# A change to a kernel

A Trainium2 kernel in raw Bass. Each change is traced through the code before it is run; then its result is given, and at the end why.

## The inputs

From the reference program:

~~~python
kernel_name = 'mk_perceiver_d2_seqx_r4_ac04f2'
~~~

The reference program's inputs, by name, type and shape:

~~~text
x: float32 [128, 32, 256]
ctx_1024: float32 [128, 257, 256]
L0_xattn_Wq: float32 [256, 256]
L0_xattn_bq: float32 [256]
L0_xattn_Wk: float32 [256, 256]
L0_xattn_bk: float32 [256]
L0_xattn_Wv: float32 [256, 256]
L0_xattn_bv: float32 [256]
L0_attn_qkv_w: float32 [768, 256]
L0_attn_qkv_b: float32 [768]
L0_attn_o_w: float32 [256, 256]
L0_attn_o_b: float32 [256]
L0_ffn_w_gate: float32 [1024, 256]
L0_ffn_w_up: float32 [1024, 256]
L0_ffn_w_down: float32 [256, 1024]
L1_xattn_w_q: float32 [256, 256]
L1_xattn_w_kv: float32 [512, 256]
L1_xattn_w_out: float32 [256, 256]
L1_xattn_b_out: float32 [256]
L1_attn_W_Q: float32 [16, 64, 256]
L1_attn_b_Q: float32 [16, 64]
L1_attn_W_K: float32 [16, 64, 256]
L1_attn_b_K: float32 [16, 64]
L1_attn_W_V: float32 [16, 64, 256]
L1_attn_b_V: float32 [16, 64]
L1_attn_W_O: float32 [16, 256, 64]
L1_attn_b_O: float32 [256]
L1_ffn_gate_w: float32 [8, 256]
L1_ffn_w1: float32 [8, 256, 256]
L1_ffn_b1: float32 [8, 256]
L1_ffn_w2: float32 [8, 256, 256]
L1_ffn_b2: float32 [8, 256]
L1_ffn_w3: float32 [8, 256, 256]
L1_ffn_b3: float32 [8, 256]
L1_ffn_sw1: float32 [512, 256]
L1_ffn_sw2: float32 [512, 256]
L1_ffn_sw3: float32 [256, 512]
~~~

## The kernel

This version passes the check below. Parts that the changes do not touch are left out, as marked.

~~~python
from contextlib import ExitStack
import concourse.bass as bass
from concourse import mybir
F32 = mybir.dt.float32
F16 = mybir.dt.float16
BF16 = mybir.dt.bfloat16
U32 = mybir.dt.uint32
ALU = mybir.AluOpType
ACT = mybir.ActivationFunctionType
X = mybir.AxisListType.X
P = 128
D = 256
C = D // P
SEQ = 32
# ... lines 15 to 86 left out
STEPS = {
    "xattn": dict(
        tensor="xt_ps1 q0_ps qbk_ps s1_ps pt1_ps a1_ps y1_ps".split(),
        scalar="xt1_f q0_hi q0_hi exps1 pt1_f a1_f".split(),
        vector="ln_var1 xn1 q0_lo q0_lo exp_bias1 p1_last x_1".split(),
        gpsimd="ln_rstd1 biased1".split()),
    "selfattn": dict(
        tensor="xt_ps2 qk_ps v_ps self_s self_pt o2_ps self_y".split(),
        scalar="xt2_f qe_act v2_f self_p pt2_f sel2_act sel2_act".split(),
        vector="ln_var2 xn2 qk_f qe self_shift p2_norm sel2 sel2".split(),
        gpsimd="ln_rstd2 biased2".split()),
    "ffn": dict(
        tensor="xq_ps gate_ps gate_ps up_ps up_ps".split(),
        scalar="xqt tanh tanh".split(),
        vector="ln_var3 xq hq".split(),
        gpsimd=["ln_rstd3"]),
    "ffn_out": dict(
        tensor="hq_ps ffn_y".split(),
        scalar=["hqt"]),
    "lattn": dict(
        tensor="v4_ps xt_ps4 v4_ps q4_ps v4_ps v4_ps vl_ps k4_ps k4_ps k4_ps k4_ps".split() + ["s4_ps"] * UNITS + "l4_ps st4_ps st4_ps".split()
        + each("o4_ps st4_ps", UNITS - 2) + "o4_ps o4_ps y4_ps".split(),
        scalar="v4_f xt4_f v4_f v4_f v4_f vl_f vl_f vl_f vl_f q4_h k4_h k4_h k4_h k4_h l4_exp".split() + ["p4"] * UNITS + ["sel_act"],
        vector="ln_var4 xn4 qbd4 qbd4 qbd4 qbd4 k4_f k4_f k4_f k4_f".split() + ["s4_max"] * UNITS + ["om4"] * UNITS + "sel x_4".split(),
        gpsimd="ln_rstd4 biased4".split()),
    "attn": dict(
        tensor="xt_ps5 qk5_ps qk5_ps".split() + each("qk5_ps self5_s", 2) + "self5_s self5_s v5_ps self5_pt".split(),
        scalar="xt5_hi self5_p v5_f pt5_f".split(),
        vector="ln_var5 xn5 xt5_lo".split() + each("qk5_f", GROUPS) + "self5_shift p5_norm".split(),
        gpsimd="ln_rstd5".split()),
    "attn_out": dict(
        tensor="o5_ps self5_y".split(),
        scalar="o5_hi o5_hi".split(),
        vector="o5_lo o5_lo x_5".split(),
        gpsimd=["biased5"]),
    "gate": dict(
        tensor="xt_ps6 gate6_ps sh_ps rank_ps z_ps".split(),
        scalar="xt6_hi exps6 tanh6 xs_row xs_row h_hi".split(),
        vector="ln_var6 xn6 xt6_lo exp_bias6 top_w chosen sh_f h_lo pair_at base".split(),
        gpsimd=["ln_rstd6"]),
    "rows_in": dict(tensor=["xt_ps7"], scalar=["xt7"], vector=["held7"]),
    "expert_in": dict(
        tensor="u1_ps u3_ps".split(),
        scalar=["tanh7"],
        vector="v7 h7 w7".split()),
    "expert_out": dict(
        tensor="ht_ps x2_ps".split(),
        scalar=["ht7"],
        vector="x2 pair7 y7".split()),
    "ctx_t": dict(scalar=["tp_hi"] * NB, gpsimd=["tp_lo"] * NB),
}
WHERE = {}
for _stage, _engines in STEPS.items():
    for _engine, _names in _engines.items():
        for _name in dict.fromkeys(_names):
            assert _name not in WHERE
            WHERE[_name] = (_stage, _engine, [i + 1 for i, n in enumerate(_names) if n == _name], len(_names))
VECTOR_CHAIN = {1: 32, 2: 13, 5: 6, 6: 16}
LANE_SIGNALS = ("x_in", "stored", "l_in", "n_in", "t_in0_", "t_in1_", "xs_out", "xs_free", "y_free", "e_in", "y_out") + tuple(f"vector_chain{part}_" for part in VECTOR_CHAIN) + tuple(
    f"{stage}_{engine}" for stage in STEPS for engine in STEPS[stage])
SETUP_SIGNALS = ["const_in", "ffn_in", "pool_set", "ffn_abs", "ffn_sum", "dve_setup", "w_in", "w_hi", "w_split", "lane_0_over", "first_over", "w_raw0", "w_raw1", "w2_hi", "w2_lo", "row_ps", "row_3", "experts_in", "expert_b_in", "rows_held", "pe_goes", "wqk_ps", "wqk", "spare_in", "plan", "planned", "rows_given", "may_load", "rows_going", "out_pair", "out_sum"] + [
    f"pairs_in{k}" for k in range(OUT_SLOTS)] + [f"out_done{k}" for k in range(OUT_SLOTS)] + [
    f"{n}{lane}" for n in LANE_SIGNALS for lane in range(LANES)]
ORDER = {
    "first": dict(
        tensor=("ooyoyyooyooyooyyooooyooyoooyooyooooyoyooyooooooyyooyyoooyo"),
        scalar=("oyoyyoyoyoooooyooooyoooyyoyooyoyyooooyooyyooo"),
        vector=("yyyyoyooooooyyyyyoyyoooyyyoyyoyooooyoooyooyoyyyyooyyooyyyyoyoyyyooyyyyooyyooyyooooyoyyyyyyo"),
        gpsimd=("yoyoyoyooyo"),
        sync=("yyyyyyyyooo"),
    ),
    "between": dict(
        tensor=("oooyooooooooooooooooooooooyooyyooyyyyooyyooyoooooo"),
        scalar=("oooooooooooooooooyyooyyoyooyoooyyoyyoyoyoyy"),
        vector=("oyyyyyooooooooooooooooooooooyyoyoyooyoyoyyoyoyyyyooooyooooooyy"),
        gpsimd=("yoooooo"),
        sync=("ooo"),
    ),
    "second": dict(
        tensor=("ooyyyoyoyyyyyoyoyo"),
        scalar=("ooyooyooooyy"),
        vector=("yyyyooyoyoooooyyoooyooyooooyyoooyyooyoooooooo"),
        gpsimd=("yoooo"),
        sync=("o"),
    ),
    "third": dict(
        tensor=("yooyo"),
        scalar=("oyo"),
        vector=("yyyoooo"),
        gpsimd=("oo"),
        sync=("o"),
    ),
}
def total(trip, n, k):
    t, ahead = trip
    return t * n + (ahead * n + k)
def interleave(order, engine, older, older_trip, younger, younger_trip):
    steps = {"o": older(engine, older_trip), "y": younger(engine, younger_trip)}
    for c in order:
        next(steps[c])
    for rest in steps.values():
        assert not [0 for _ in rest]
def previous(trip):
    return trip[0], trip[1] - 1
def following(trip):
    return trip[0], trip[1] + 1
def alone(steps):
    for _ in steps:
        pass
def in_turns(first, second):
    for _ in first:
        next(second)
    for _ in second:
        pass
def carve(memory, at, words, dt=F32):
    a = memory[:, at:at + words]
    return a if dt == F32 else a.bitcast(dt)
def build(nc, x_in, ctx_t, ctx_n, ctx_l, weights, ffn, experts, expert_b, consts, biases, rows, mid, sorted_rows, pair_rows, out):
    ctx = ExitStack()
    with ctx:
        def sb(name, shape, dt):
            return ctx.enter_context(nc.sbuf_tensor(name, shape, dt))
        def sem(name):
            return ctx.enter_context(nc.semaphore(name))
        cst = sb("cst", [P, C_COLS], F32)
        bias = sb("bias", [P, B_COLS], F32)
        row_bias = sb("row_bias", [P, 4, D], F32)
        ident16 = sb("ident16", [P, P], F16)
        identb = sb("identb", [P, P], BF16)
        causal_b = sb("causal_b", [P, SEQ], BF16)
        ones = sb("ones", [P, P], F32)
        quad32 = sb("quad32", [P, NB], F32)
        ones32 = sb("ones32", [P, NB, SEQ], F32)
        qk_bias = sb("qk_bias", [P, 5], F32)
        before_b = sb("before_b", [P, P], BF16)
        ones_b = sb("ones_b", [P, P], BF16)
        spare_row = sb("spare_row", [P, ROW], F32)
        next_row = sb("next_row", [P, EXPERTS], F32)
        plan_f = sb("plan_f", [P, 4, EXPERTS], F32)
# ... lines 226 to 269 left out
        psum = ctx.enter_context(nc.psum_tensor("ps", [P, 8, 512], F32))
        def lane_buffers(k):
            def own(name, shape, dt):
                return sb(f"{name}_{k}", shape, dt)
            return dict(
# ... lines 275 to 277 left out
                op=own("op", [P, C, P], F32), last_cols=own("last_cols", [P, P], F32), neg_max=own("neg_max", [P, UNITS, 2], F16),
# ... lines 279 to 290 left out
            def did(name):
                stage, engine, _, per_tile = WHERE[name]
                k = reached.get((stage, engine), 0)
                assert STEPS[stage][engine][k] == name, (stage, engine, k, name)
                reached[stage, engine] = (k + 1) % per_tile
                return s[f"{stage}_{engine}{lane}"], 1
            return at, did
        def product(pe, dst, pairs):
            n = len(pairs)
            last = None
            for i, ((lh, ll), (rh, rl)) in enumerate(pairs):
                for j, (a, b) in enumerate([(lh, rh), (lh, rl), (ll, rh)]):
                    last = pe.matmul(dst, a, b, start=i == 0 and j == 0, stop=i == n - 1 and j == 2)
            return last
        def by_feature(pe, dst, weight, act, chunks):
            for i, oc in enumerate(chunks):
                for kc in range(C):
                    last = pe.matmul(dst[:, i * P:(i + 1) * P], weight[:, kc, oc * P:(oc + 1) * P], act[:, kc], start=(kc == 0), stop=(kc == 1))
            return last
        def by_feature_pair(pe, dst, weight, act, chunks):
            for i, oc in enumerate(chunks):
                last = product(pe, dst[:, i * P:(i + 1) * P], [((weight[0][:, kc, oc * P:(oc + 1) * P], weight[1][:, kc, oc * P:(oc + 1) * P]),
                                                                (act[0][:, kc], act[1][:, kc])) for kc in range(C)])
            return last
        def by_token(pe, dst, weight, act, k=C):
            for kc in range(k):
                last = pe.matmul(dst, act[:, kc], weight[:, kc], start=(kc == 0), stop=(kc == k - 1))
            return last
        def first_half(lane):
            me = own[lane]
            x0, x, xn, xt, bn, mv, var_eps, rstd = me["x0"], me["x"], me["xn"], me["xt"], me["bn"], me["mv"], me["var_eps"], me["rstd"]
            qk_f, q0, op, last_cols, neg_max, small, waited = me["qk_f"], me["q0"], me["op"], me["last_cols"], me["neg_max"], me["small"], me["waited"]
# ... lines 323 to 347 left out
            om4 = carve(arena, 1536, 512).rearrange("p (r c b q) -> p r c b q", r=2, c=C, b=NB)
            pt4 = carve(arena, 2048, 1024).rearrange("p (c i m n) -> p c i m n", c=C, i=2, m=2)
            kp = carve(arena, 3076, 2056).rearrange("p (c b m) -> p c b m", c=C, b=NB)
# ... lines 351 to 356 left out
            recip = carve(arena, 7948, 128).rearrange("p (c n) -> p c n", c=C)
# ... lines 358 to 421 left out
            def tensor1(pe, t):
                def need(name, n=1):
                    pe.wait_ge(*at(t, name, n))
# ... lines 425 to 469 left out
                for j in range(2):
                    pe.matmul(ps[:, 2 + j, 0:D], identb[:, :], causal_b[:, :].unsqueeze(1).to_broadcast([P, 8, SEQ]), start=True, stop=False)
# ... lines 472 to 512 left out
            def tensor2(pe, t):
                def need(name, n=1):
                    pe.wait_ge(*at(t, name, n))
                def keys_to_values(b):
                    if b >= 2:
                        need("v4_f", b - 1)
                    for m in range(2):
                        last = product(pe, ps[:, 2 + b % 2, m * D:(m + 1) * D], [
                            ((ctx_tp[:, 0, kc, b, m * P:(m + 1) * P], ctx_tp[:, 1, kc, b, m * P:(m + 1) * P]),
                             (xkv[0][:, kc, D:2 * D], xkv[1][:, kc, D:2 * D])) for kc in range(C)])
                    last.then_inc(*did("v4_ps"))
                    yield
                def last_value():
                    for kc in range(C):
                        for a, r in ((0, 0), (0, 1), (1, 0)):
                            for b in range(NB):
                                last = pe.matmul(ps[SEQ * b:SEQ * (b + 1), 0, 0:D], ctx_tp[:, a, kc, b, KEYS - 1:KEYS].to_broadcast([P, SEQ]),
                                                 xkv[r][:, kc, D:2 * D], start=(kc == 0 and a == 0 and r == 0), stop=(kc == 1 and a == 1))
                    last.then_inc(*did("vl_ps"))
                    yield
                def keys(b):
                    if b == 0:
                        need("vl_f", NB)
                        need("qbd4", 4)
                    elif b == 1:
                        need("v4_f", NB)
                    else:
                        need("k4_f", b - 1)
                    for oc in range(C):
                        last = product(pe, ps[:, 2 * (b % 2) + oc, 0:KEYS], [
                            ((xkv[0][:, kc, oc * P:(oc + 1) * P], xkv[1][:, kc, oc * P:(oc + 1) * P]),
                             (ctx_tp[:, 0, kc, b, :], ctx_tp[:, 1, kc, b, :])) for kc in range(C)])
                    last.then_inc(*did("k4_ps"))
                    yield
                def queries(c, b, i):
                    return qbd_f[64 * i:64 * i + 64, c, b].rearrange("p h q -> p (h q)")
                def scores(u):
                    b, c = u // 2, u % 2
                    if u < 2:
                        need("k4_f", 3 + u)
                    else:
                        need("s4_max", u - 1)
                    need("k4_h", b + 1)
                    for i in range(2):
                        last = pe.matmul(ps[:, 2 * c + i, 0:KEYS], qbd16[64 * i:64 * i + 64, c, b].rearrange("p h q -> p (h q)"),
                                         kp16[64 * i:64 * i + 64, c, b, :], start=True, stop=True)
                    last.then_inc(*did("s4_ps"))
                    yield
                def last_keys():
                    need("s4_max", UNITS)
                    for c in range(C):
                        for i in range(2):
                            for b in range(NB):
                                pe.matmul(ps[SEQ * b:SEQ * (b + 1), i, c * P:(c + 1) * P], neg_max[:, 2 * b + c, i:i + 1].to_broadcast([P, SEQ]), ident16[:, :],
                                          start=(c == 0), stop=False)
                    for c in range(C):
                        for b in range(NB):
                            for i in range(2):
                                last = pe.matmul(ps[SEQ * b:SEQ * (b + 1), i, c * P:(c + 1) * P],
                                                 kp[64 * i:64 * i + 64, c, b, KEYS - 1:KEYS].to_broadcast([64, SEQ]), queries(c, b, i),
                                                 start=False, stop=(c == C - 1))
                    last.then_inc(*did("l4_ps"))
                    yield
                def turned_scores(v):
                    b, c = v // 2, 1 - v % 2
                    if v == 1:
                        need("l4_exp")
                    elif v >= 2:
                        need("om4", v - 1)
                    for i in range(2):
                        pe.matmul(ps[:, 2 * c + i, 0:2 * P], neg_max[:, 2 * b + c, i:i + 1].to_broadcast([P, P]),
                                  ident16[:, :].unsqueeze(1).to_broadcast([P, 2, P]), start=True, stop=False)
                    for m in range(2):
                        for i in range(2):
                            last = pe.matmul(ps[:, 2 * c + i, m * P:(m + 1) * P], kp[64 * i:64 * i + 64, c, b, m * P:(m + 1) * P], queries(c, b, i),
                                             start=False, stop=(m == 1))
                    last.then_inc(*did("st4_ps"))
                    yield
                def values(v):
                    b, c = v // 2, 1 - v % 2
                    need("p4", v + 1)
                    if v == 0:
                        need("l4_exp")
                    for m in range(3):
                        for one in range(2):
                            for r in range(4):
                                i, part = r // 2, slice(64 * (r % 2), 64 * (r % 2) + 64)
                                feats = slice(P * c + SEQ * r, P * c + SEQ * (r + 1))
                                dst = ps[SEQ * r:SEQ * (r + 1), 2 * c, 256 + 64 * one:320 + 64 * one]
                                if m < 2:
                                    last = pe.matmul(dst, ones[:, 0:SEQ] if one else vp[:, b, m, feats], pt4[:, c, i, m, part],
                                                     start=(m == 0 and not one), stop=False)
                                else:
                                    last = pe.matmul(dst, ones32[:, b] if one else vl[:, b, feats], plast[:, i, c, part],
                                                     start=False, stop=bool(one))
                    last.then_inc(*did("o4_ps"))
                    yield
                need("hq")
                for k in range(8):
                    last = pe.transpose(ps[:, 0, k * 64:(k + 1) * 64].bitcast(BF16), hq[:, k * P:(k + 1) * P], identb[:, :])
                last.then_inc(*did("hq_ps"))
                yield
                need("hqt")
                wt = ffn_w[:, 2, :].rearrange("p (k n) -> p k n", k=8)
                for k in range(8):
                    last = pe.matmul(ps[:, 1, 0:D], hqt[:, k], wt[:, k, :], start=(k == 0), stop=(k == 7))
                last.then_inc(*did("ffn_y"))
                yield
                yield from keys_to_values(0)
                pe.wait_ge(*at(t, "xn4"))
                for c in range(C):
                    last = pe.transpose(ps[:, 0, c * P:(c + 1) * P], xn[:, c * P:(c + 1) * P], ident)
                last.then_inc(*did("xt_ps4"))
                yield
                yield from keys_to_values(1)
                need("xt4_f")
                for oc in range(C):
                    for kc in range(C):
                        last = pe.matmul(ps[:, 1, oc * P:(oc + 1) * P], w1("xq", C, D)[:, kc, oc * P:(oc + 1) * P], xt_f[:, kc], start=(kc == 0), stop=(kc == 1))
                last.then_inc(*did("q4_ps"))
                yield
                yield from keys_to_values(2)
                yield from keys_to_values(3)
                yield from last_value()
                for b in range(NB):
                    yield from keys(b)
                for u in range(UNITS):
                    yield from scores(u)
                yield from last_keys()
                yield from turned_scores(0)
                yield from turned_scores(1)
                for v in range(UNITS):
                    yield from values(v)
                    if v + 2 < UNITS:
                        yield from turned_scores(v + 2)
                need("sel")
                for c in range(C):
                    last = pe.matmul(ps[:, 0, 0:D], op_f[:, c], w1("xo", C, D)[:, c], start=(c == 0), stop=(c == 1))
                last.then_inc(*did("y4_ps"))
                yield
            def act_copy(act, t, dst, src, done, ready, n=1):
                act.wait_ge(*at(t, ready, n))
                act.activation(dst, src, ACT.Copy).then_inc(*did(done))
                yield
            def scalar1(act, t):
                yield from act_copy(act, t, xt[:, :, :].rearrange("p c n -> p (c n)"), ps[:, 0, 0:D], "xt1_f", "xt_ps1")
                act.wait_ge(*at(t, "q0_ps"))
                for c in range(C):
                    act.activation(q0[:, 0, c], ps[:, 1, c * P:(c + 1) * P], ACT.Identity, bias=qk_bias[:, c:c + 1]).then_inc(*did("q0_hi"))
                    yield
                act.wait_ge(*at(t, "exp_bias1"))
                act.activation(probs, ps[:, 0, 0:KEYS], ACT.Exp, bias=small[:, 3:4], accum_out=small[:, 4:5]).then_inc(*did("exps1"))
                yield
                yield from act_copy(act, t, pt1, ps[:, 1, 0:384], "pt1_f", "pt1_ps")
                yield from act_copy(act, t, op[:, :, :].rearrange("p c n -> p (c n)"), ps[:, 2, 0:D], "a1_f", "a1_ps")
                yield from act_copy(act, t, xt[:, :, :].rearrange("p c n -> p (c n)"), ps[:, 0, 0:D], "xt2_f", "xt_ps2")
                act.wait_ge(*at(t, "qk_f"))
                act.activation(qe[:, :, :, 0, :], qk_f[:, 0:2].rearrange("p c (b q) -> p c b q", b=NB), ACT.Copy, scale=parity[:, 0:1]).then_inc(*did("qe_act"))
                yield
                yield from act_copy(act, t, v2, ps[:, 0, 0:D], "v2_f", "v_ps")
                act.wait_ge(*at(t, "self_shift"))
                act.activation(s2, s2, ACT.Exp, scale=16 ** -0.5).then_inc(*did("self_p"))
                yield
                yield from act_copy(act, t, pt2.rearrange("p g n -> p (g n)"), ps[:, 1, :], "pt2_f", "self_pt")
                act.wait_ge(*at(t, "o2_ps"))
                for c in range(C):
                    act.activation(op[:, c].rearrange("p (b q) -> p b q", b=NB), ps[:, :, 64 * c:64 * c + SEQ], ACT.Identity,
                                   scale=parity[:, 0:1], bias=bcol("bv0")[:, c:c + 1]).then_inc(*did("sel2_act"))
                    yield
                yield from act_copy(act, t, xqt.rearrange("p c n -> p (c n)"), ps[:, 3, 0:P].bitcast(BF16), "xqt", "xq_ps")
                act.wait_ge(*at(t, "gate_ps", 1))
                act.activation(th3[:, 0:512], ps[:, 0, :], ACT.Tanh, scale=small[:, 11:12]).then_inc(*did("tanh"))
                yield
                act.wait_ge(*at(t, "gate_ps", 2))
                act.activation(th3[:, 512:1024], ps[:, 1, :], ACT.Tanh, scale=small[:, 11:12]).then_inc(*did("tanh"))
                yield
            def scalar2(act, t):
                def v_out(b):
                    yield from act_copy(act, t, vp[:, b].rearrange("p m n -> p (m n)"), ps[:, 2 + b % 2, :], "v4_f", "v4_ps", b + 1)
                def exponentials(v):
                    c = 1 - v % 2
                    act.wait_ge(*at(t, "st4_ps", v + 1))
                    act.activation(pt4[:, c].rearrange("p i m n -> p i (m n)"), ps[:, 2 * c:2 * c + 2, 0:2 * P], ACT.Exp, scale=64.0).then_inc(*did("p4"))
                    yield
                yield from act_copy(act, t, hqt.rearrange("p k n -> p (k n)"), ps[:, 0, :].bitcast(BF16), "hqt", "hq_ps")
                yield from v_out(0)
                yield from act_copy(act, t, xt_f.rearrange("p c n -> p (c n)"), ps[:, 0, 0:D], "xt4_f", "xt_ps4")
                yield from v_out(1)
                yield from v_out(2)
                yield from v_out(3)
                act.wait_ge(*at(t, "vl_ps"))
                for b in range(NB):
                    act.activation(vl[:, b], ps[:, 0, 0:D], ACT.Copy, scale=quad32[:, b:b + 1]).then_inc(*did("vl_f"))
                    yield
                act.wait_ge(*at(t, "qbd4", 4))
                act.activation(qbd16.rearrange("p c b h q -> p (c b h q)"), qbd_f.rearrange("p c b h q -> p (c b h q)"), ACT.Copy).then_inc(*did("q4_h"))
                yield
                for b in range(NB):
                    act.wait_ge(*at(t, "k4_f", b + 1))
                    act.activation(kp16[:, :, b], kp[:, :, b], ACT.Copy).then_inc(*did("k4_h"))
                    yield
                for b in range(2):
                    yield from tp_hi(act, following(t), b)
                act.wait_ge(*at(t, "l4_ps"))
                act.activation(plast.rearrange("p i c n -> p i (c n)"), ps[:, 0:2, 0:2 * P], ACT.Exp, scale=64.0).then_inc(*did("l4_exp"))
                yield
                for v in range(UNITS):
                    yield from exponentials(v)
                    if v in (2, 4):
                        yield from tp_hi(act, following(t), 1 + v // 2)
                act.wait_ge(*at(t, "om4", UNITS))
                act.activation(op_f.rearrange("p c n -> p (c n)"), om4[:, 0].rearrange("p c b q -> p (c b q)"), ACT.Copy, scale=parity[:, 0:1]).then_inc(*did("sel_act"))
                yield
            def vector_steps(dve, t, part):
                chain, made = s[f"vector_chain{part}_{lane}"], [0]
                def need(name, n=1):
                    dve.wait_ge(*at(t, name, n))
                def then(ins):
                    made[0] += 1
                    ins.then_inc(chain, 1)
                    yield
                    dve.wait_ge(chain, total(t, VECTOR_CHAIN[part], made[0]))
                def pause():
                    made[0] += 1
                    dve.memset(waited[:, :], 0.0).then_inc(chain, 1)
                    yield
                def normalise(n, src):
                    yield from then(dve.bn_stats(bn[:, :], src))
                    yield from pause()
                    yield from then(dve.bn_aggr(mv[:, :], bn[:, :]))
                    dve.tensor_scalar(var_eps[:, :], mv[:, 1:2], EPS, None, ALU.add).then_inc(*did(f"ln_var{n}"))
                    yield
                    need(f"ln_rstd{n}")
                    return dve.tensor_scalar(xn[:, :], src, mv[:, 0:1], rstd[:, 0:1], ALU.subtract, ALU.mult)
                def normalised(n, src):
                    ins = yield from normalise(n, src)
                    ins.then_inc(*did(f"xn{n}"))
                    yield
                return made, need, then, pause, normalise, normalised
            def vector1(dve, t):
                made, need, then, pause, normalise, normalised = vector_steps(dve, t, 1)
                dve.wait_ge(s[f"x_in{lane}"], total(t, 16, 16))
                yield from normalised(1, x0[:, :])
                need("q0_hi", 2)
                for c in range(C):
                    dve.scalar_tensor_tensor(q0[:, 1, c], ps[:, 1, c * P:(c + 1) * P], qk_bias[:, c:c + 1], q0[:, 0, c], ALU.add, ALU.subtract).then_inc(*did("q0_lo"))
                    yield
# ... lines 760 to 768 left out
                yield from then(dve.reciprocal(small[:, 5:6], small[:, 4:5]))
# ... lines 770 to 777 left out
                dve.tensor_tensor(qk_f[:, :, :], ps[:, 1].rearrange("p (c n) -> p c n", c=4),
                                  bcol("bqk0").unsqueeze(2).to_broadcast([P, 4, P]), ALU.add).then_inc(*did("qk_f"))
# ... lines 780 to 788 left out
                dve.tensor_tensor(s2v, psv, tops.unsqueeze(3).to_broadcast([P, 2, 8, SEQ]), ALU.subtract).then_inc(*did("self_shift"))
                yield
                need("self_p")
                s2n = s2.rearrange("p (n k) -> p n k", k=SEQ)
                yield from then(dve.tensor_reduce(small[:, 64:80], s2n, X, ALU.add))
                yield from then(dve.reciprocal(small[:, 80:96], small[:, 64:80]))
                dve.tensor_tensor(s2n, s2n, small[:, 80:96].unsqueeze(2).to_broadcast([P, 16, SEQ]), ALU.mult).then_inc(*did("p2_norm"))
                yield
                need("sel2_act", 2)
                for c in range(C):
                    opv = op[:, c].rearrange("p (b q) -> p b q", b=NB)
                    dve.scalar_tensor_tensor(opv, ps[:, :, 64 * c + SEQ:64 * c + 2 * SEQ], parity[:, 1:2], opv, ALU.mult, ALU.add).then_inc(*did("sel2"))
                    yield
                need("self_y")
                need("biased2")
                yield from then(dve.tensor_tensor(x[:, :], ps[:, 0, 0:D], x[:, :], ALU.add))
                ins = yield from normalise(3, x[:, :])
                yield from then(ins)
                yield from then(dve.tensor_reduce(small[:, 8:9], xn[:, :], X, ALU.max, apply_absolute_value=True))
                yield from then(dve.tensor_scalar(small[:, 10:11], small[:, 8:9], 1e-5, 1.0 / 127.0, ALU.max, ALU.mult))
                yield from then(dve.reciprocal(small[:, 9:10], small[:, 10:11]))
                yield from then(dve.tensor_scalar(xq_f, xn[:, :], small[:, 9:10], ROUND, ALU.mult, ALU.add))
                yield from then(dve.tensor_scalar(small[:, 11:12], small[:, 10:11], ffn_inv[:, 0:1], 0.5, ALU.mult, ALU.mult))
                dve.tensor_scalar(xq, xq_f, ROUND, 127.0, ALU.subtract, ALU.min).then_inc(*did("xq"))
                yield
                yield from then(dve.tensor_scalar(small[:, 12:13], small[:, 10:11], ffn_inv[:, 1:2], small[:, 11:12], ALU.mult, ALU.mult))
                for i in range(2):
                    cols = slice(512 * i, 512 * (i + 1))
                    need("tanh", i + 1)
                    yield from then(dve.scalar_tensor_tensor(r3[:, cols], th3[:, cols], 1.0, ps[:, i, :], ALU.add, ALU.mult))
                for i in range(2):
                    cols = slice(512 * i, 512 * (i + 1))
                    need("up_ps", i + 1)
                    yield from then(dve.tensor_tensor(r3[:, cols], r3[:, cols], ps[:, 2 + i, :], ALU.mult))
                yield from then(dve.tensor_reduce(small[:, 13:14], r3, X, ALU.max, apply_absolute_value=True))
                yield from then(dve.tensor_scalar(small[:, 13:14], small[:, 13:14], small[:, 12:13], 1e-5, ALU.mult, ALU.max))
                yield from then(dve.reciprocal(small[:, 14:15], small[:, 13:14]))
                yield from then(dve.tensor_scalar(small[:, 15:16], small[:, 14:15], small[:, 12:13], 127.0, ALU.mult, ALU.mult))
                yield from then(dve.tensor_scalar(rq3, r3, small[:, 15:16], ROUND, ALU.mult, ALU.add))
                dve.tensor_scalar(hq, rq3, ROUND, 127.0, ALU.subtract, ALU.min).then_inc(*did("hq"))
                yield
                assert made[0] == VECTOR_CHAIN[1], made[0]
            def vector2(dve, t):
                made, need, then, pause, normalise, normalised = vector_steps(dve, t, 2)
                yield from then(dve.tensor_scalar(small[:, 16:17], small[:, 13:14], ffn_inv[:, 2:3], 1.0 / 127.0, ALU.mult, ALU.mult))
                need("ffn_y")
                yield from then(dve.scalar_tensor_tensor(x[:, :], ps[:, 1, 0:D], small[:, 16:17], x[:, :], ALU.mult, ALU.add))
                ins = yield from normalise(4, x[:, :])
                ins.then_inc(*did("xn4"))
                yield
                queries = ps[:, 1, 0:D].rearrange("p (c b q) -> p c b q", c=C, b=NB)
                need("q4_ps")
                for h in range(4):
                    dve.tensor_scalar(qbd_f[:, :, :, h, :], queries, mask4[:, h:h + 1], None, ALU.mult).then_inc(*did("qbd4"))
                    yield
                for b in range(NB):
                    need("k4_ps", b + 1)
                    dve.tensor_copy(kp[:, :, b], ps[:, 2 * (b % 2):2 * (b % 2) + 2, 0:KEYS]).then_inc(*did("k4_f"))
                    yield
                for u in range(UNITS):
                    c = u % 2
                    need("s4_ps", u + 1)
                    dve.tensor_reduce(neg_max[:, u, :], ps[:, 2 * c:2 * c + 2, 0:KEYS], X, ALU.max, negate=True).then_inc(*did("s4_max"))
                    yield
                for v in range(UNITS):
                    b, c = v // 2, 1 - v % 2
                    need("o4_ps", v + 1)
                    yield from then(dve.reciprocal(recip[:, c], ps[:, 2 * c, 320:384]))
                    dve.tensor_tensor(om4[:, :, c, b, :], ps[:, 2 * c, 256:320].rearrange("p (r q) -> p r q", r=2),
                                      recip[:, c].rearrange("p (r q) -> p r q", r=2), ALU.mult).then_inc(*did("om4"))
                    yield
                need("sel_act")
                op_n = op_f.rearrange("p c n -> p (c n)")
                dve.scalar_tensor_tensor(op_n, om4[:, 1].rearrange("p c b q -> p (c b q)"), parity[:, 1:2], op_n, ALU.mult, ALU.add).then_inc(*did("sel"))
                yield
                need("y4_ps")
                need("biased4")
                dve.tensor_tensor(x[:, :], ps[:, 0, 0:D], x[:, :], ALU.add).then_inc(*did("x_4"))
                yield
                assert made[0] == VECTOR_CHAIN[2], made[0]
            def power(pool, t, n):
                pool.wait_ge(*at(t, f"ln_var{n}"))
                pool.tensor_tensor(rstd[:, :], var_eps[:, :], neg_half[:, :], ALU.pow).then_inc(*did(f"ln_rstd{n}"))
                yield
            def add_bias(pool, t, n, dst, row):
                pool.wait_ge(*at(t, f"xn{n}"))
                pool.tensor_tensor(dst, dst, row_bias[:, row, :], ALU.add).then_inc(*did(f"biased{n}"))
                yield
            def gpsimd1(pool, t):
                yield from power(pool, t, 1)
                yield from add_bias(pool, t, 1, x0[:, :], 0)
                yield from power(pool, t, 2)
                yield from add_bias(pool, t, 2, x[:, :], 1)
                yield from power(pool, t, 3)
            def gpsimd2(pool, t):
                yield from power(pool, t, 4)
                yield from add_bias(pool, t, 4, x[:, :], 2)
                for b in range(NB):
                    yield from tp_lo(pool, following(t), b)
            return dict(ctx_lf=ctx_lf, tensor=(tensor1, tensor2), scalar=(scalar1, scalar2), vector=(vector1, vector2), gpsimd=(gpsimd1, gpsimd2),
                        sync=(sync1, sync2), scalar_before=scalar_before, gpsimd_before=gpsimd_before, load_n=load_n, load_t=load_t,
                        load_l=load_l, load_x=load_x, at=at)
        def second_half(lane):
            me = own[lane]
            x0, x, xn, bn, mv, var_eps, rstd = me["x0"], me["x"], me["xn"], me["bn"], me["mv"], me["var_eps"], me["rstd"]
            small, idx, waited = me["small"], me["idx"], me["waited"]
            at, did = signals(lane)
            ps = psum[:, 4 * lane:4 * lane + 4, :]
            arena = mem[:, ARENA_2[lane]:ARENA_2[lane] + LANE_2]
            v5 = carve(arena, 0, 1024)
            s5 = carve(arena, 1024, 512)
            pt5 = carve(arena, 1536, 512).rearrange("p (g n) -> p g n", g=GROUPS)
            o5 = carve(arena, 2048, 1024, F16).rearrange("p (l j n) -> p l j n", l=2, j=8)
            xt = me["xt"][:, :, :].rearrange("p c n -> p (c n)").bitcast(F16).rearrange("p (l c n) -> p l c n", l=2, c=C)
            xt_p = [xt[:, part] for part in range(2)]
            qk_f = carve(arena, 3072, 1024).rearrange("p (s c n) -> p s c n", s=2, c=4)
            th6 = carve(arena, 0, 512)
            h_f = carve(arena, 512, 512)
            h_p = carve(arena, 1024, 512, F16).rearrange("p (l n) -> p l n", l=2)
            xs = carve(mem, XS_AT + 2 * ROW * lane, 2 * ROW).rearrange("p (k n) -> p k n", k=2)
            oh, oh_sum, row_f, pair_f, pair_u = me["oh"], me["oh_sum"], me["row_f"], me["pair_f"], me["pair_u"]
            def load_x(sp, trip, first=False):
                if not first:
                    sp.wait_ge(*at(previous(trip), "x_5"))
                sp.dma_start(x0[:, :], mid[bass.ds(total(trip, LANES, lane), 1)].rearrange("t p d -> (t p) d")).then_inc(s[f"x_in{lane}"], 16)
            def sync1(sp, t):
                return
                yield
            def sync2(sp, t):
                if not (isinstance(t[0], int) and t[0] == TRIPS - 1):
                    load_x(sp, following(t))
                yield
            def transpose_x(pe, t, n):
# ... lines 922 to 927 left out
            def tensor1(pe, t):
                def need(name, n=1):
                    pe.wait_ge(*at(t, name, n))
# ... lines 931 to 945 left out
                def queries_keys(g):
                    if g >= 2:
                        need("qk5_f", g - 1)
                    bank = ps[:, g % 2]
                    by_feature_pair(pe, bank[:, 0:D], w2("aq", C, WIDE), xt_p, range(2 * g, 2 * g + 2))
                    by_feature_pair(pe, bank[:, D:2 * D], w2("ak", C, WIDE), xt_p, range(2 * g, 2 * g + 2)).then_inc(*did("qk5_ps"))
# ... lines 952 to 971 left out
                def need(name, n=1):
                    pe.wait_ge(*at(t, name, n))
# ... lines 974 to 1007 left out
            def act_copy(act, t, dst, src, done, ready, n=1):
                act.wait_ge(*at(t, ready, n))
                act.activation(dst, src, ACT.Copy).then_inc(*did(done))
# ... lines 1011 to 1023 left out
            def scalar1(act, t, joined=False):
# ... lines 1025 to 1033 left out
                act.activation(s5, s5, ACT.Exp, scale=64 ** -0.5).then_inc(*did("self5_p"))
# ... lines 1035 to 1045 left out
            def scalar2(act, t):
# ... lines 1047 to 1054 left out
                act.activation(small[:, 48:56], ps[:, 3, 0:EXPERTS], ACT.Exp, bias=small[:, 40:41], accum_out=small[:, 41:42]).then_inc(*did("exps6"))
                yield
                act.wait_ge(*at(t, "sh_ps"))
                act.activation(th6, ps[:, 1, :], ACT.Tanh, scale=0.5).then_inc(*did("tanh6"))
# ... lines 1059 to 1061 left out
                for k in range(2):
                    act.activation(xs[:, k, 0:D], xn[:, :], ACT.Copy, scale=small[:, 88 + k:89 + k]).then_inc(*did("xs_row"))
# ... lines 1064 to 1067 left out
                def need(name, n=1):
                    dve.wait_ge(*at(t, name, n))
                def then(ins):
                    made[0] += 1
                    ins.then_inc(chain, 1)
                    yield
                    dve.wait_ge(chain, total(t, VECTOR_CHAIN[part], made[0]))
# ... lines 1075 to 1097 left out
            def vector1(dve, t, joined=False):
# ... lines 1099 to 1105 left out
                for g in range(GROUPS):
# ... lines 1107 to 1109 left out
                    dve.tensor_tensor(qk_f[:, g % 2], ps[:, g % 2].rearrange("p (c n) -> p c n", c=4),
                                      bcol("bqk1")[:, 4 * g:4 * g + 4].unsqueeze(2).to_broadcast([P, 4, P]), ALU.add).then_inc(*did("qk5_f"))
# ... lines 1112 to 1118 left out
                dve.tensor_tensor(s5v, psv, small[:, 64:80].unsqueeze(2).to_broadcast([P, 16, SEQ]), ALU.subtract).then_inc(*did("self5_shift"))
# ... lines 1120 to 1122 left out
                yield from then(dve.reciprocal(small[:, 80:96], small[:, 64:80]))
                dve.tensor_tensor(s5v, s5v, small[:, 80:96].unsqueeze(2).to_broadcast([P, 16, SEQ]), ALU.mult).then_inc(*did("p5_norm"))
# ... lines 1125 to 1129 left out
            def vector2(dve, t):
# ... lines 1131 to 1149 left out
                yield from then(dve.reciprocal(small[:, 43:44], small[:, 41:42]))
# ... lines 1151 to 1157 left out
                yield from then(dve.tensor_tensor(oh[:, :, :], const("iota8").unsqueeze(1).to_broadcast([P, 2, EXPERTS]),
                                                  small[:, 56:58].unsqueeze(2).to_broadcast([P, 2, EXPERTS]), ALU.is_equal))
# ... lines 1160 to 1173 left out
                yield from then(dve.tensor_tensor(row_f[:, 1:3], oh[:, :, :], row_f[:, 0].unsqueeze(1).to_broadcast([P, 2, EXPERTS]), ALU.mult))
# ... lines 1175 to 1188 left out
            def add_bias(pool, t, n, dst, row):
                pool.wait_ge(*at(t, f"xn{n}"))
                pool.tensor_tensor(dst, dst, row_bias[:, row, :], ALU.add).then_inc(*did(f"biased{n}"))
# ... lines 1192 to 1209 left out
        def expert_tiles(lane):
# ... lines 1211 to 1240 left out
            def tensor1(pe, t):
                at_w = expert(pe, t) * E_WORDS
                pe.wait_ge(*at(t, "xt7"))
                for bank, cols, name in ((1, 0, "u1_ps"), (3, D, "u3_ps")):
                    for kc in range(C):
                        last = pe.matmul(ps[:, bank, 0:D], xt7[:, kc], mem[:, bass.ds(at_w + (EXPERTS_AT + 2 * D * kc + cols), D)],
# ... lines 1247 to 1270 left out
            def scalar1(act, t):
                act.wait_ge(*at(t, "v7"))
                act.activation(th7, v7, ACT.Tanh, scale=0.5).then_inc(*did("tanh7"))
                yield
            def scalar2(act, t):
                act.wait_ge(*at(t, "ht_ps"))
                act.activation(ht7.rearrange("p c n -> p (c n)"), ps[:, 2, 0:D], ACT.Copy, scale=0.5).then_inc(*did("ht7"))
# ... lines 1278 to 1332 left out
        def skewed(part, name, engine, lanes, trips=TRIPS, begun=False, left=False):
# ... lines 1334 to 1423 left out
        def _(pool):
# ... lines 1425 to 1431 left out
            pool.tensor_copy(ident16[:, :], ident).then_inc(s["pool_set"], 1)
            pool.tensor_scalar(quad32[:, :], quad, 1.0 / SEQ, None, ALU.mult).then_inc(s["pool_set"], 1)
            pool.tensor_scalar(ones32[:, :, :], quad.unsqueeze(2).to_broadcast([P, NB, SEQ]), 1.0 / SEQ, None, ALU.mult).then_inc(s["pool_set"], 1)
# ... lines 1435 to 1438 left out
            pool.tensor_copy(before_b[:, :], const("before")).then_inc(s["pool_set"], 1)
# ... lines 1440 to 1474 left out
        def _(pe):
# ... lines 1476 to 1488 left out
            for ec in range(C):
                last = pe.matmul(psum[:, 2, 2 * C:2 * C + 1], bcol("bq0")[:, ec:ec + 1].to_broadcast([P, P]), bcol("bk0")[:, ec:ec + 1],
# ... lines 1491 to 1498 left out
            product(pe, psum[:, 3, 0:D], [((bv1_p[:, 0, k:k + 1].to_broadcast([P, P]), bv1_p[:, 1, k:k + 1].to_broadcast([P, P])),
# ... lines 1500 to 1508 left out
        def _(dve):
# ... lines 1510 to 1519 left out
            step(dve.reciprocal(stat[:, 4:7], ffn_inv[:, :]))
# ... lines 1521 to 1558 left out
            plan(dve.tensor_tensor(past, const("tile_no").unsqueeze(2).to_broadcast(shape), plan_f[:, 0].unsqueeze(1).to_broadcast(shape), ALU.is_ge))
            plan(dve.tensor_reduce(tile_f[:, 0], past, X, ALU.add))
            plan(dve.tensor_scalar(tile_f[:, 0], tile_f[:, 0], EXPERTS - 1.0, None, ALU.min))
            plan(dve.tensor_tensor(steps_of, past, plan_f[:, 1].unsqueeze(1).to_broadcast(shape), ALU.mult))
# ... lines 1563 to 1590 left out
        "before": p[:, None] < p[None], "tile_no": np.tile(np.arange(E_LOADS)[None], (P, 1)),
# ... lines 1592 to 1618 left out
    columns = {
        "bq0": _columns(a["L0_xattn_bq"]), "bk0": _columns(a["L0_xattn_bk"]),
        "bqk0": _columns(qkv_b[0:2 * D]), "bv0": _columns(qkv_b[2 * D:3 * D]),
        "bqk1": np.concatenate([m[:, 2 * g:2 * g + 2] for g in range(GROUPS) for m in (bq, bk)], axis=1),
        "bv1": _columns(a["L1_attn_b_V"].reshape(-1)),
    }
# ... lines 1625 to 1648 left out
~~~

## The check

Each version is built for the chip and then run in the instruction-level simulator with its race detector on. The run must end, and the outputs must be finite and agree with the reference within bounds. A version can fail by a data race, a semaphore race, a deadlock, NaN or inf, wrong values, a read of memory that it has not written, or a refusal by the build. The simulator fills memory that was never written with NaN and refuses most reads of bytes that still belong to an earlier tile.

## Change 1, to the kernel above

~~~diff
--- before.py
+++ after.py
@@ -575,16 +575,15 @@
                     yield
                 def turned_scores(v):
                     b, c = v // 2, 1 - v % 2
-                    if v == 1:
-                        need("l4_exp")
-                    elif v >= 2:
-                        need("om4", v - 1)
+                    bank = ps[:, 2 + v % 2, :].rearrange("p (i n) -> p i n", i=2)
+                    if v >= 2:
+                        need("p4", v - 1)
                     for i in range(2):
-                        pe.matmul(ps[:, 2 * c + i, 0:2 * P], neg_max[:, 2 * b + c, i:i + 1].to_broadcast([P, P]),
-                                  ident16[:, :].unsqueeze(1).to_broadcast([P, 2, P]), start=True, stop=False)
+                        pe.matmul(bank[:, i], neg_max[:, 2 * b + c, i:i + 1].to_broadcast([P, P]),
+                                  ident16[:, :].unsqueeze(1).to_broadcast([P, 2, P]), start=(i == 0), stop=False)
                     for m in range(2):
                         for i in range(2):
-                            last = pe.matmul(ps[:, 2 * c + i, m * P:(m + 1) * P], kp[64 * i:64 * i + 64, c, b, m * P:(m + 1) * P], queries(c, b, i),
+                            last = pe.matmul(bank[:, i, m * P:(m + 1) * P], kp[64 * i:64 * i + 64, c, b, m * P:(m + 1) * P], queries(c, b, i),
                                              start=False, stop=(m == 1))
                     last.then_inc(*did("st4_ps"))
                     yield
@@ -593,12 +592,14 @@
                     need("p4", v + 1)
                     if v == 0:
                         need("l4_exp")
+                    if v >= 2:
+                        need("om4", v - 1)
                     for m in range(3):
                         for one in range(2):
                             for r in range(4):
                                 i, part = r // 2, slice(64 * (r % 2), 64 * (r % 2) + 64)
                                 feats = slice(P * c + SEQ * r, P * c + SEQ * (r + 1))
-                                dst = ps[SEQ * r:SEQ * (r + 1), 2 * c, 256 + 64 * one:320 + 64 * one]
+                                dst = ps[SEQ * r:SEQ * (r + 1), v % 2, 256 + 64 * one:320 + 64 * one]
                                 if m < 2:
                                     last = pe.matmul(dst, ones[:, 0:SEQ] if one else vp[:, b, m, feats], pt4[:, c, i, m, part],
                                                      start=(m == 0 and not one), stop=False)
@@ -692,7 +693,7 @@
                 def exponentials(v):
                     c = 1 - v % 2
                     act.wait_ge(*at(t, "st4_ps", v + 1))
-                    act.activation(pt4[:, c].rearrange("p i m n -> p i (m n)"), ps[:, 2 * c:2 * c + 2, 0:2 * P], ACT.Exp, scale=64.0).then_inc(*did("p4"))
+                    act.activation(pt4[:, c].rearrange("p i m n -> p i (m n)"), ps[:, 2 + v % 2, :].rearrange("p (i n) -> p i n", i=2), ACT.Exp, scale=64.0).then_inc(*did("p4"))
                     yield
                 yield from act_copy(act, t, hqt.rearrange("p k n -> p (k n)"), ps[:, 0, :].bitcast(BF16), "hqt", "hq_ps")
                 yield from v_out(0)
@@ -853,8 +854,8 @@
                 for v in range(UNITS):
                     b, c = v // 2, 1 - v % 2
                     need("o4_ps", v + 1)
-                    yield from then(dve.reciprocal(recip[:, c], ps[:, 2 * c, 320:384]))
-                    dve.tensor_tensor(om4[:, :, c, b, :], ps[:, 2 * c, 256:320].rearrange("p (r q) -> p r q", r=2),
+                    yield from then(dve.reciprocal(recip[:, c], ps[:, v % 2, 320:384]))
+                    dve.tensor_tensor(om4[:, :, c, b, :], ps[:, v % 2, 256:320].rearrange("p (r q) -> p r q", r=2),
                                       recip[:, c].rearrange("p (r q) -> p r q", r=2), ALU.mult).then_inc(*did("om4"))
                     yield
                 need("sel_act")
~~~

### Trace

1. The diff, hunk by hunk.
   - `turned_scores`: both halves `i` move from banks `2*c` and `2*c+1` into one bank, `2 + v % 2`, at columns 0:256 and 256:512. `start` becomes `(i == 0)`. The waits on `l4_exp` (v=1) and `om4` (v>=2) go, and `p4` at v-1 comes in for v>=2.
   - `values`: adds `need("om4", v - 1)` for v>=2. The destination bank goes from `2 * c` to `v % 2`, columns 256:384.
   - `exponentials`: reads 512 columns of bank `2 + v % 2`.
   - `vector2`: the reciprocal and the product read bank `v % 2`.

2. Are the first turned scores free to write? `last_keys` begins with `need("s4_max", UNITS)`, so every reader of the score banks 0 to 3 has finished. v=0 writes bank 2 and v=1 writes bank 3. The removed `l4_exp` wait guarded banks 0 and 1, which `ps[:, 0:2, 0:2 * P]` reads. Bank 3 is not among them, so that removal closes.

3. Reuse of the score banks. v=2 writes bank 2 after `p4` >= 1, which is exponentials(0), the reader of bank 2. v=5 writes bank 3 after `p4` >= 4, which is exponentials(3). v=7 needs `p4` >= 6, exponentials(5), the reader of bank 3. Each is the right previous reader.

4. Reuse of the value banks. values(0) writes bank 0 after `need("l4_exp")`, and values(1) writes bank 1 after the same wait earlier on the queue. values(2) needs `om4` >= 1, which is the product of v=0 and the last read of bank 0. values(7) needs `om4` >= 6, product v=5, on bank 1. The reciprocal precedes its product through `then`, so both reads are covered. `y4_ps` overwrites bank 0 after `sel`, which follows all eight products through `sel_act`.

5. Does `pt4[:, c]` lose its write-after-read order? exponentials(2) rewrites `pt4[:, 1]`, which values(0) reads. It waits for `st4_ps` >= 3, raised by turned_scores(2), issued after values(0). The Trainium skill (TensorE) states that matmuls start and complete in program order, so that increment also means values(0) is done. `recip[:, c]` at v=2 is rewritten after `o4_ps` >= 3, which follows `om4` >= 1. Both hold.

6. Can the new waits form a cycle? turned_scores(2) comes after values(0), which already needed `p4` >= 1. values(2) needs `om4` >= 1, and DVE supplies that from `o4_ps` >= 1, raised by values(0). ACT needs only `st4_ps` in order. No engine waits on its own later step. The yields do not change in number, so the `ORDER` strings and the `did` counts stand.

7. Accumulation bits in the shared bank. At i=0 `start=True` clears the bits of the whole 2 KiB bank on four quadrants and writes columns 0:256. At i=1 `start=False` finds the bits of columns 256:512 clear and overwrites. The four key products then add where the bits are set. In values, `start=(m == 0 and not one)` clears each quadrant `r` once, and the `one=1` columns then find clear bits. Arithmetic is sound. Shapes hold as well: `bank[:, i]` is [128, 256], and the activation pairs [128, 2, 256] with [128, 2, 256].

8. Which part of the array does each key product use? The operands are `kp[64 * i:64 * i + 64, c, b, m * P:(m + 1) * P]` and `queries(c, b, i)`, which starts at partition `64 * i`. So i=0 contracts over rows 0-63 and i=1 over rows 64-127: K is 64, at two different row tiles. The output covers all 128 partitions.

9. Where do these two row tiles write? For v=0, m=0:
   - i=0 goes to bank 2, columns 0:128.
   - i=1 goes to bank 2, columns 256:384.
   - m=1 repeats this at columns 128:256 and 384:512.
   
   Before the change i=0 went to bank `2*c` and i=1 to `2*c+1`, so the row tiles never met in a bank. `scores` (`ps[:, 2 * c + i, ...]`) and `last_keys` (`ps[SEQ * b:..., i, ...]`) keep the same separation.

10. Does something order the pair? The four matmuls follow each other on `pe` with no wait between them, and only the last carries an increment. Queue order does not keep them apart: the Trainium skill (TensorE) says matmuls in distinct row groups run concurrently, a few ns apart in start. The Trainium skill (PSUM) states that different row tiles cannot access one PSUM bank at the same time, that software must prevent it, and that such writes into one bank × quadrant raise a collision at four or more fp32 columns. Here each writes 128 columns on all four quadrants. Disjoint columns do not help, because the conflict is by bank and quadrant. This repeats for m=0 and m=1 and for v=0 to 7.

11. Could the values matmuls have the same problem? Their operands `vp[:, b, m, feats]` and `pt4[:, c, i, m, part]` span 128 partitions. They differ only in column tile, `SEQ * r`, with disjoint output partitions, and that sharing is allowed. The `neg_max` products also use 128 rows. The finding stays with the key products.

12. Weighing. The semaphore rewiring closes for every reader and writer, and the accumulation bits give the right sums, so hang, NaN and wrong values by bookkeeping are unlikely. What stays open is two unordered row tiles writing one PSUM bank, met at the first turned_scores(0) of a tile and on every schedule. The forecast is a PSUM bank conflict, provided that the checker models row-tile concurrency; the printed lines do not settle that.

Verdict before the run: it fails with a data race (chance of passing: 27 in 100).

### Result

The version failed with a data race.

~~~text
PsumBankConflict: PSUM bank conflict (core 0): PE WRITE(ps) and the earlier PE WRITE(ps) both use PSUM bank 2, partitions 0-31, and nothing orders them: the earlier instruction is PE instruction #458 and engine PE is only synchronized with PE instructions through #423. PSUM collision: two Tensor Engine matmuls from different row tiles (stationary operands at SBUF partitions 0 and 64, tiling mode 64x128) write the same PSUM bank quadrant (partitions 0-127 and 0-127) without ordering. The PE array runs different row tiles of one tiling mode concurrently; on trn2 this is NRT error 1004 (PSUM_COLLISION) at 4 or more fp32 columns per matmul and silently wrong sums at 1-2 columns.
Prior Instruction I-2528 :  PE Matmult out=[dt.float32@ps_set+1024:[[4096, 128], [1, 128]]] in=[dt.float32@mem_set+512:[[44856, 64], [1, 128]], dt.float32@mem_set+4104:[[44856, 64], [1, 128]]] start_tensor_calc=False stop_tensor_calc=False tile_size=(64, 128) tile_position=(0, 0) 
Current Instruction I-2529 :  PE Matmult out=[dt.float32@ps_set+1280:[[4096, 128], [1, 128]]] in=[dt.float32@mem_set+2871296:[[44856, 64], [1, 128]], dt.float32@mem_set+2874888:[[44856, 64], [1, 128]]] start_tensor_calc=False stop_tensor_calc=False tile_size=(64, 128) tile_position=(64, 0) 
~~~

## Trying a fix

Step 10 found this. The message's pair is step 9's first: PE WRITE I-2528, row tile (0, 0), at `ps_set+1024`, and I-2529, row tile (64, 0), at `ps_set+1280`, both bank 2. The earlier is #458; PE is synchronized only through #423.

~~~diff
--- before.py
+++ after.py
@@ -105,6 +105,6 @@
         scalar=["hqt"]),
     "lattn": dict(
-        tensor="v4_ps xt_ps4 v4_ps q4_ps v4_ps v4_ps vl_ps k4_ps k4_ps k4_ps k4_ps".split() + ["s4_ps"] * UNITS + "l4_ps st4_ps st4_ps".split()
-        + each("o4_ps st4_ps", UNITS - 2) + "o4_ps o4_ps y4_ps".split(),
+        tensor="v4_ps xt_ps4 v4_ps q4_ps v4_ps v4_ps vl_ps k4_ps k4_ps k4_ps k4_ps".split() + ["s4_ps"] * UNITS + "l4_ps st4_half st4_ps st4_half st4_ps".split()
+        + each("o4_ps st4_half st4_ps", UNITS - 2) + "o4_ps o4_ps y4_ps".split(),
         scalar="v4_f xt4_f v4_f v4_f v4_f vl_f vl_f vl_f vl_f q4_h k4_h k4_h k4_h k4_h l4_exp".split() + ["p4"] * UNITS + ["sel_act"],
         vector="ln_var4 xn4 qbd4 qbd4 qbd4 qbd4 k4_f k4_f k4_f k4_f".split() + ["s4_max"] * UNITS + ["om4"] * UNITS + "sel x_4".split(),
@@ -582,8 +582,12 @@
                         pe.matmul(bank[:, i], neg_max[:, 2 * b + c, i:i + 1].to_broadcast([P, P]),
                                   ident16[:, :].unsqueeze(1).to_broadcast([P, 2, P]), start=(i == 0), stop=False)
-                    for m in range(2):
-                        for i in range(2):
+                    for i in range(2):
+                        if i == 1:
+                            need("st4_half", v + 1)
+                        for m in range(2):
                             last = pe.matmul(bank[:, i, m * P:(m + 1) * P], kp[64 * i:64 * i + 64, c, b, m * P:(m + 1) * P], queries(c, b, i),
                                              start=False, stop=(m == 1))
+                        if i == 0:
+                            last.then_inc(*did("st4_half"))
                     last.then_inc(*did("st4_ps"))
                     yield
~~~

Both products of row tile 0 now finish before row tile 64 starts, and the `p4` wait orders the next use of the bank. PE waits only on its own earlier increment, so no cycle appears, and the yields keep their number. The signal count per tile rises from 29 + UNITS to 37 + UNITS when UNITS is 8. The left-out `each` likely repeats three names as it does two. A fault hidden behind this one remains possible. Chance of passing: 88 in 100.

The patched version stopped with an error in the simulator.

~~~text
RuntimeError: I-2535: start=False matmul into ps outside an open accumulation group in that PSUM bank (none started, already stopped, or the data belongs to another group): missing start=True?
~~~

### A second try, on top of the first

The first cause was right: the run reports no bank conflict, and the first fault had hidden a second one. I-2535 is a `start=False` matmul in a bank with no open group. It is likely the first row-tile-64 product of `turned_scores(0)`, a few wait instructions after row tile 0. Bank 2 is opened once, by the `neg_max` product with `start=(i == 0)`. The product at i=0, m=1 then carries `stop=(m == 1)`, which closes the bank's group before both products of i=1. The change set this off by putting two halves, formerly in two banks with a stop each, into one group. Its own order, with i=0 before i=1 at m=1, also stopped early. One stop belongs on the last of the four products. In `last_keys` and `values` each stop ends its own bank and quadrant.

~~~diff
--- before.py
+++ after.py
@@ -587,5 +587,5 @@
                         for m in range(2):
                             last = pe.matmul(bank[:, i, m * P:(m + 1) * P], kp[64 * i:64 * i + 64, c, b, m * P:(m + 1) * P], queries(c, b, i),
-                                             start=False, stop=(m == 1))
+                                             start=False, stop=(i == 1 and m == 1))
                         if i == 0:
                             last.then_inc(*did("st4_half"))
~~~

The group now opens at the first `neg_max` product and closes only at i=1, m=1, so every `start=False` matmul between lies inside it. Nothing reads the bank before `st4_ps`, which that last product raises. Counts, waits and sums stay as they were. The remaining risk is another fault later in the value banks, where each quadrant still has one start and one final stop; that weighs little. Chance of passing: 88 in 100.

The patched version passed the check.

The passing run confirms both patches together: the `st4_half` wait orders the row tiles, and the single stop closes the shared group; it was not run on a chip. The first patch alone stopped at the group error. The cure keeps the bank layout and gives up only the overlap of the two row tiles. That `each` repeats three names was a guess at a left-out line; the build and run agree. No other printed place needs mending.

## Why change 1 failed

Before the change, `ps[:, 2 * c + i, ...]` gave each row tile its own bank, so no wait was needed between them. As each product writes 128 columns, a chip would be expected to raise error 1004 (this kernel on a chip: not run).

The second rule is the simulator's, borne out by its error and by the passing run: a `start=False` matmul issued as in this kernel needs a group that is still open in its bank and quadrant. A `stop=True` closes it, also for products that write other columns. The two halves here are interleaved and share one start, so they form one group and need one stop, after all their products. Groups that follow one another in a bank, as for `q4_ps`, or that lie in different quadrants of it, as in `values`, each keep their own start and stop. Two banks with a start and a stop each had met this before the change. On trn2 the flag for the last matmul has no measured effect, so this second fault belongs to the check rather than to the sums on a chip.

The trace in hindsight. The forecast was right, and steps 8 to 10 decided it. Step 6 is false in "ACT needs only `st4_ps` in order": `scalar2` also waits on `l4_ps` before the exponentials, calls `tp_hi` at v 2 and 4, whose body is left out, and waits for `om4` at UNITS afterwards. Its freedom from cycles therefore partly rested on unseen lines. Step 7 followed `start` and the accumulation bits but not `stop`, and so missed the second fault. Step 12's open doubt, whether the checker models row-tile concurrency, is settled: it does. The new `p4` and `om4` waits, out of reach in the first run, passed with the patched version.

To carry over. When a change packs several matmul outputs into one PSUM bank, read the start partition and row count of each pair's operands: unordered products from different row tiles of one tiling mode collide in a shared bank and quadrant even at disjoint columns. Then recheck `stop` as well as `start`: the shared group must stay open until its last product.
